# A change to a kernel

A Trainium2 kernel in raw Bass. Each change is traced through the code before it is run; then its result is given, and at the end why.

## The inputs

From the reference program:

~~~python
kernel_name = 'mk_flamingo_gated_d2_seqx_r4_d9bf8c'
~~~

The reference program's inputs, by name, type and shape:

~~~text
x: float32 [8, 512, 256]
ctx_1024: float32 [8, 512, 256]
mask_BxSxS2_ik0: int32 [8, 512, 512]
g_xattn: float32 [2]
g_ffn: float32 [2]
L0_xattn_Wq: float32 [256, 256]
L0_xattn_bq: float32 [256]
L0_xattn_Wk: float32 [256, 256]
L0_xattn_bk: float32 [256]
L0_xattn_Wv: float32 [256, 256]
L0_xattn_bv: float32 [256]
L0_xattn_Wo: float32 [256, 256]
L0_xattn_bo: float32 [256]
L0_ffn_w1: float32 [1024, 256]
L0_ffn_b1: float32 [1024]
L0_ffn_w2: float32 [256, 1024]
L0_ffn_b2: float32 [256]
L1_xattn_Wq: float32 [256, 256]
L1_xattn_bq: float32 [256]
L1_xattn_Wk: float32 [256, 256]
L1_xattn_bk: float32 [256]
L1_xattn_Wv: float32 [256, 256]
L1_xattn_bv: float32 [256]
L1_xattn_qn_scale: float32 [256]
L1_xattn_qn_bias: float32 [256]
L1_xattn_kn_scale: float32 [256]
L1_xattn_kn_bias: float32 [256]
L1_xattn_vn_scale: float32 [256]
L1_xattn_vn_bias: float32 [256]
L1_xattn_Wo: float32 [256, 256]
L1_xattn_bo: float32 [256]
L1_ffn_gate_w: float32 [256, 8]
L1_ffn_gate_b: float32 [8]
L1_ffn_w1: float32 [8, 256, 1024]
L1_ffn_w3: float32 [8, 256, 1024]
L1_ffn_w2: float32 [8, 1024, 256]
~~~

## The kernel

This version passes the check below. Parts that the changes do not touch are left out, as marked.

~~~python
# ... lines 1 to 5 stand in the diff
F32R = mybir.dt.float32r
I32, U32 = mybir.dt.int32, mybir.dt.uint32
ALU, ACT, AX = mybir.AluOpType, mybir.ActivationFunctionType, mybir.AxisListType
P = 128
BATCH, SEQ, D = 8, 512, 256
T = BATCH * SEQ
NT = T // P
TPB = SEQ // P
KC = D // P
H, DH = 16, D // 16
FF = 1024
FC = FF // P
NE, TOPK = 8, 2
BLK = 256
NBLK = T * TOPK // BLK + NE - 1
ROWS = NBLK * BLK
BT = BLK // P
WIDE = D + 2
# ... lines 24 to 26 left out
class Steps:
    def __init__(self, eng, sem):
        self.eng, self.sem, self.base, self.n = eng, sem, 0, 0
    def start(self, base):
        self.base, self.n = base, 0
    def done(self, ins):
        self.n += 1
        ins.then_inc(self.sem, 1)
    def wait(self):
        self.eng.wait_ge(self.sem, self.base + self.n)
def bcast_rows(vector_ap, n):
    return vector_ap.rearrange("(a n) -> a n", a=1).broadcast_to([P, n])
def row(vector_ap):
    return vector_ap.rearrange("(a n) -> a n", a=1)
QK_A, QK_B, FOLD = 6, 5, 4
QK_OWN = DH - QK_A - QK_B
PV_OWN = 7
# ... lines 44 to 50 stand in the diff
        sb = lambda n, s, d=F32: ctx.enter_context(nc.sbuf_tensor("a_" + n, s, d))
        sem = lambda n: ctx.enter_context(nc.semaphore("a_" + n))
        two = lambda n, s, d=F32: [sb(f"{n}{p}", s, d) for p in range(2)]
        wq = sb("wq", [P, KC, D])
        wkv = sb("wkv", [P, KC, 2 * D])
        wo = sb("wo", [P, KC, D])
        bias_row = sb("bias_row", [1, 4 * D])
# ... lines 58 to 63 stand in the diff
        shift = sb("shift", [P, NT])
        cT = two("cT", [P, KC, P])
        xn = two("xn", [P, D])
        xnT = sb("xnT", [P, KC, P])
# ... lines 68 to 96 left out
        ps = ctx.enter_context(nc.psum_tensor("a_ps", [P, 8, 512], F32))
        ps_T, ps_s, ps_q, ps_y = (ps[:, n, 0:D] for n in range(4))
        ps_kv, ps_x, ps_h = (ps[:, n, :] for n in range(4, 7))
        ps_o, ps_e = ps[:, 7, 0:D], ps[:, 7, D:D + PV_OWN * H]
        x_in = [sem(f"x_in{n}") for n in range(3)]
        biases_in, w_in, f_in, g_in, z_out = sem("biases_in"), sem("w_in"), sem("f_in"), sem("g_in"), sem("z_out")
        bias_split, consts, tanh_done = sem("bias_split"), sem("consts"), sem("tanh_done")
        stats_done, rstd_done, shift_done = sem("stats_done"), sem("rstd_done"), sem("shift_done")
        c_in, c_used = [sem(f"c_in{p}") for p in range(2)], sem("c_used")
# ... lines 106 to 120 left out
        heads = lambda a, n: a.rearrange("p (i d j) -> p i d j", i=n, d=DH)
# ... lines 122 to 133 left out
        def wait(eng, semaphore, count):
            if count > 0:
                eng.wait_ge(semaphore, count)
        block = ctx.enter_context(nc.Block())
        @block.sync
        def _(sp):
            xv = x.rearrange("(t p) d -> p t d", p=P)
            k2 = lambda w: w.rearrange("(c p) n -> p c n", p=P)
            cv = ctxT.rearrange("(c p) t -> p c t", p=P)
# ... lines 143 to 153 left out
            sp.dma_start(wkv[:, :, 0:D], k2(Wk)).then_inc(w_in, 16)
            sp.dma_start(wkv[:, :, D:2 * D], k2(Wv)).then_inc(w_in, 16)
            sp.dma_start(wq[:, :, :], k2(Wq)).then_inc(w_in, 16)
            sp.dma_start(wo[:, :, :], k2(Wo)).then_inc(w_in, 16)
            context(1)
            x_part(1)
            sp.dma_start(w1[:, :, :], k2(w1T)).then_inc(f_in, 16)
            sp.dma_start(w2[:, :, :], k2(w2T)).then_inc(f_in, 16)
            sp.dma_start(b1c[:, :], b1).then_inc(f_in, 16)
            sp.dma_start(b2_row[:, :], row(b2)).then_inc(f_in, 16)
            x_part(2)
            for t in range(2, NT):
                context(t)
                if t == TPB:
                    sp.wait_ge(consts, 7)
                    reps = ROWS // P // PER_ZERO
# ... lines 170 to 176 stand in the diff
            pool.dma_start(gl[:, 2:4], bcast_rows(g_ffn, 2)).then_inc(g_in, 16)
            pool.memset(ident_f[:, :], 0.0).then_inc(consts, 1)
            pool.memset(ones3[:, :], 1.0).then_inc(consts, 1)
            pool.memset(half[:, :], -0.5).then_inc(consts, 1)
            pool.wait_ge(consts, 3)
            pool.affine_select(out=ident_f[:, :], in_=ident_f[:, :], compare_op=ALU.not_equal, fill=1.0,
                               base=0, pattern=[[-1, P]], channel_multiplier=1).then_inc(consts, 1)
            pool.memset(ones_h[:, :], 1.0).then_inc(consts, 1)
            pool.memset(blank[:, :, 0:D + 1], 0.0).then_inc(consts, 1)
            pool.memset(blank[:, :, D + 1:WIDE].bitcast(I32), T).then_inc(consts, 1)
            def x_deviations(n):
                tiles = span(PARTS_OF_X[n])
                pool.wait_ge(stats_done, n + 1)
                pool.tensor_tensor(mu_rs[:, 1, tiles], eps_t[:, tiles], half[:, tiles], ALU.pow).then_inc(rstd_done, 1)
                pool.wait_ge(rstd_done, n + 1)
                pool.tensor_tensor(shift[:, tiles], shift[:, tiles], mu_rs[:, 1, tiles], ALU.mult).then_inc(shift_done, 1)
# ... lines 193 to 407 left out
        def _(dve):
            steps = Steps(dve, chain)
            def x_stats(n):
                tiles = PARTS_OF_X[n]
                dve.wait_ge(x_in[n], 16)
                for t in tiles:
                    steps.done(tile_stats(dve, X, stats, t))
                steps.wait()
                for t in tiles:
                    steps.done(dve.bn_aggr(mu_rs[:, :, t], stats[:, t, :]))
# ... lines 418 to 433 stand in the diff
                                             keys(k_sb[t % 2][:, 0:QK_OWN * H], QK_OWN), ALU.mult))
                steps.wait()
                wait(dve, s_ps, t - 1)
                dve.tensor_reduce(own_s[t % 2][:, :], own_qk[:, :].rearrange("p (n d) -> p n d", d=QK_OWN), AX.X, ALU.add)\
                    .then_inc(own_made, 1)
            def largest(t):
# ... lines 440 to 443 left out
                dve.tensor_tensor(sm[:, :].rearrange("p (i j) -> p i j", i=H), s3, wide(mx), ALU.subtract).then_inc(s_ready, 1)
# ... lines 445 to 462 left out
            def update(t):
                dve.wait_ge(y_ps, t + 1)
                dve.scalar_tensor_tensor(out=X[:, t, :], in0=ps_y, scalar=tg[:, 0:1], in1=X[:, t, :],
                                         op0=ALU.mult, op1=ALU.add).then_inc(y_used, 1)
                dve.wait_ge(y_used, t + 1)
                steps.done(tile_stats(dve, X, stats, t))
            def f_update(t):
                dve.wait_ge(f_out, t + 1)
                dve.tensor_tensor(X[:, t, :], ps_y, X[:, t, :], ALU.add).then_inc(f_used, 1)
                dve.wait_ge(f_used, t + 1)
                tile_stats(dve, X, stats, t)
            def f_layernorm(b):
# ... lines 475 to 478 left out
                steps.done(dve.tensor_scalar(shift[:, pair], mu_rs[:, 0, pair], -1.0, None, ALU.mult))
                dve.tensor_scalar(eps_t[:, pair], mu_rs[:, 1, pair], 1e-5, None, ALU.add).then_inc(f_stats, 1)
            def f_low(b):
                dve.wait_ge(x_high, b + 1)
# ... lines 483 to 489 stand in the diff
                if block_of(t, 4) is not None:
                    f_low(block_of(t, 4))
# ... lines 492 to 505 left out
                if t == -2:
                    x_stats(2)
# ... lines 508 to 513 stand in the diff
    return X[:, t, :]
def col(mu_rs, k, t):
    return mu_rs[:, k, t:t + 1] if isinstance(t, int) else mu_rs[:, k, bass.ds(t, 1)]
# ... lines 517 to 521 left out
def layernorm_stats(dve, steps, stats, mu_rs, var_eps, eps, stats_done, tiles):
# ... lines 523 to 525 left out
    dve.tensor_scalar_add(var_eps[:, span(tiles)], mu_rs[:, 1, span(tiles)], eps).then_inc(stats_done, 1)
# ... lines 527 to 532 left out
PARTS = 6
HROWS = PARTS * DH
MROWS = 2
# ... lines 536 to 551 stand in the diff
    return [n for n in range(NT) if split_of(n) == unit]
def group_at(unit):
    return unit // 4 if unit % 4 == 0 and 0 <= unit < NUNITS else None
def maxima_at(unit):
# ... lines 556 to 562 stand in the diff
def bank_m_events(unit):
    early, late = [], []
    if group_at(unit - 5) is not None:
# ... lines 566 to 568 left out
    if group_at(unit + 2) is not None:
        early.append(("rows", group_at(unit + 2)))
    b, u = divmod(unit, UNITS)
    if 1 <= b <= BATCH and u in (3, 4):
# ... lines 573 to 579 stand in the diff
        sem = lambda n: ctx.enter_context(nc.semaphore("x_" + n))
        two = lambda n, s, d=F32: [sb(f"{n}{p}", s, d) for p in range(2)]
        pair = lambda n: [sem(n + "0"), sem(n + "1")]
        QS = two("QS", [HROWS + MROWS, H, SEQ], BF16)
        KS = two("KS", [HROWS + MROWS, H, SEQ], BF16)
# ... lines 585 to 610 stand in the diff
        mx = two("mx", [P, 4, TPB])
        mp = two("mp", [P, TPB, MROWS, 4], BF16)
        rows = sb("rows", [MROWS * 4, SEQ], BF16)
# ... lines 614 to 616 left out
        OTn = sb("OTn", [P, GROUPS, SEQ])
        ones_k = OTn[:, 0, 0:D].bitcast(BF16)
        cT = lambda n: (parts[1][n - 2][:, 0, :, 0:2 * P].bitcast(F32) if 2 <= n < EARLY else cT_two[n % 2][:, :, :])
# ... lines 620 to 636 stand in the diff
        mq_in, mk_in = sem("mq_in"), sem("mk_in")
        q_masked, k_masked = sem("q_masked"), sem("k_masked")
        kv_ps, kv_var, kv_shift, kv_used = (sem(n) for n in ("kv_ps", "kv_var", "kv_shift", "kv_used"))
        xn_done, xT_ps, xT_sb = sem("xn_done"), sem("xT_ps"), sem("xT_sb")
# ... lines 641 to 647 stand in the diff
        st_ready, exp_done, pv_done, o_sb = sem("st_ready"), sem("exp_done"), sem("pv_done"), sem("o_sb")
        UNITS_RUN = range(FIRST_UNIT, LAST_UNIT)
        m_use, m_freed, m_before = {}, {}, {}
        last = None
        for unit in UNITS_RUN:
# ... lines 653 to 655 left out
                    if e[0] in ("spread", "output"):
                        m_freed[e] = len(m_freed) + 2
# ... lines 658 to 663 stand in the diff
            k2 = lambda w: w.rearrange("(c p) n -> p c n", p=P)
            cv = ctxT.rearrange("(c p) t -> p c t", p=P)
            def context(n):
# ... lines 667 to 711 stand in the diff
                sp.dma_start(wo[at, :, :], wo4[j // 2, j % 2]).then_inc(wo_in, 16)
                sp.dma_start(v_scale[at, :], v_s[j]).then_inc(wo_in, 16)
                sp.dma_start(v_shift[at, :], v_b[j]).then_inc(wo_in, 16)
            sp.dma_start(o_row, row(bo)).then_inc(wo_in, 16)
            for unit in UNITS_RUN:
                for n in tiles_at(unit + 4):
# ... lines 718 to 734 stand in the diff
                        keep_part(b, 0)
                    if spread_of(b) == unit:
                        keep_part(b, 1)
# ... lines 738 to 763 stand in the diff
                pool.tensor_tensor(mu_rs[:, 1, tiles], var_eps[:, tiles], half[:, tiles], ALU.pow).then_inc(rstd_done, 1)
            def kv_deviations(n):
# ... lines 766 to 769 left out
                pool.tensor_tensor(nm3[p][:, 1:3], nm3[p][:, 1:3], rs3[p][:, 1:3], ALU.mult).then_inc(kv_shift, 1)
            def q_deviations(n):
# ... lines 772 to 775 left out
                pool.tensor_tensor(nm3[p][:, 0:1], nm3[p][:, 0:1], rs3[p][:, 0:1], ALU.mult).then_inc(q_shift, 1)
            def part_at(n, k):
                b, j = divmod(n, TPB)
                return parts[b % 2][k][:, :, :, j * P:(j + 1) * P].rearrange("p k c n -> p (k c) n")
# ... lines 780 to 806 stand in the diff
                    q_deviations(n)
                if unit == FIRST_UNIT + 4:
# ... lines 809 to 812 left out
                for b, j in k_masks:
                    mask_of_k(b, j)
# ... lines 815 to 821 stand in the diff
                    mm = pe.matmul(bank_of(n), cT(n)[:, c, :], wkv[:, c, :], start=(c == 0), stop=False)
                mm.then_inc(c_used, 1)
                pe.matmul(bank_of(n), ones3[:, :], bias3[:, 1:3, :].rearrange("p k n -> p (k n)"), start=False, stop=True).then_inc(kv_ps, 1)
# ... lines 825 to 830 left out
            def project_q(n):
# ... lines 832 to 835 left out
                pe.matmul(out, ones3[:, :], bias3[:, 0, :], start=False, stop=True).then_inc(q_ps, 1)
            def turn_qk(n):
                pe.wait_ge(q_used, n + 1)
                for k in range(2):
                    for c in range(KC):
                        at = 2 * k + c
                        mm = pe.transpose(bank_of(n)[:, at * P:(at + 1) * P], t_qk(n)[:, k, c * P:(c + 1) * P], ident_f[:, :])
                mm.then_inc(turned, 1)
# ... lines 844 to 850 stand in the diff
                          start=True, stop=True).then_inc(s1_ps, 1)
            def scores(unit, k):
                b, u = divmod(unit, UNITS)
                g, kc = divmod(u, TPB)
                e, h = 4 * unit + k, 4 * g + k
                if unit == 0 and k == 0:
                    pe.wait_ge(full_done, EARLY)
                if u == 0 and k == 0:
                    pe.wait_ge(k_masked, TPB * (b + 1))
                if kc == 0 and k == 0:
                    pe.wait_ge(rows_in, 16 * MROWS * (GROUPS * b + g + 1))
# ... lines 862 to 877 left out
            def bank_m(event):
# ... lines 879 to 904 left out
                else:
                    q = n % TPB
                    for g in range(GROUPS):
# ... lines 908 to 923 stand in the diff
                            turn_qk(n)
                    for m in islice(maxima, 1):
# ... lines 926 to 932 left out
                for n in tiles_at(unit):
                    project_kv(n)
# ... lines 935 to 946 stand in the diff
            def copy_xT(n):
                act.wait_ge(xT_ps, n + 1)
                act.activation(xnT(n), bank_of(n)[:, 0:D], ACT.Copy).then_inc(xT_sb, 1)
            def normalise_kv(n):
# ... lines 951 to 954 left out
                if n > EARLY:
                    act.wait_ge(turned, n)
                act.activation(t_qk(n)[:, 1, :], bank_of(n)[:, 0:D], ACT.Identity, bias=nm[:, 1:2], scale=rs[:, 1:2])
                if b > 2:
                    act.wait_ge(pv_done, UNITS * (b - 2))
                act.activation(V[b % 3][:, j, :, 0:DH].rearrange("p (e c) d -> p c e d", c=2), by_head(bank_of(n)[:, D:2 * D]),
                               ACT.Identity, bias=nm[:, 2:3], scale=rs[:, 2:3]).then_inc(kv_used, 1)
# ... lines 962 to 965 left out
            def part_at(n, k):
                b, j = divmod(n, TPB)
# ... lines 968 to 985 stand in the diff
                if k == 0:
                    wait(act, pv_done, unit - 1)
                act.activation(PT[unit % 2][:, k, :], ps_st[e % 3], ACT.Exp, scale=DH ** -0.5).then_inc(exp_done, 1)
            def copy_o(g):
# ... lines 990 to 992 left out
                act.activation(OT[:, :], ps_o, ACT.Copy).then_inc(o_sb, 1)
            def copy_rows(g):
# ... lines 995 to 1009 stand in the diff
                            middle_part(n)
                    if k == 1:
                        for n in tiles_at(unit - 2):
                            copy_xT(n)
                    if k == 2:
# ... lines 1015 to 1021 stand in the diff
                        if group_at(unit + 2) is not None:
                            copy_rows(group_at(unit + 2))
                        if group_at(unit - 4) is not None:
# ... lines 1025 to 1032 stand in the diff
            def split_bias(whole, remainder, part):
                steps.done(dve.tensor_copy(part(0), whole))
                steps.wait()
                steps.done(dve.tensor_tensor(remainder, whole, part(0), ALU.subtract))
                steps.wait()
# ... lines 1038 to 1043 stand in the diff
                                  ALU.subtract, ALU.mult).then_inc(xn_done, 1)
            def kv_stats(n):
                p = n % 4
# ... lines 1047 to 1054 left out
                dve.tensor_scalar(ve3[p][:, 1:3], mv3[p][:, 1:3, 1], 1e-6, None, ALU.add).then_inc(kv_var, 1)
# ... lines 1056 to 1076 left out
            def split_maxima(g):
# ... lines 1078 to 1083 left out
                dve.scalar_tensor_tensor(out=m[:, :, 1, :], in0=largest, scalar=-1.0, in1=m[:, :, 0, :],
                                         op0=ALU.mult, op1=ALU.subtract).then_inc(max_split, 1)
# ... lines 1086 to 1091 left out
            def divide(g):
                use = m_use["spread", g]
                dve.wait_ge(m_ready, use + 1)
                dve.tensor_tensor(OTn[:, g % GROUPS, :], OT[:, :], ps_m, ALU.mult).then_inc(m_free, 1)
            def output(t):
                use = m_use["output", t]
                dve.wait_ge(m_ready, use + 1)
                dve.scalar_tensor_tensor(out=tile_of(X, t), in0=ps_m[:, 0:D], scalar=tg[:, 1:2], in1=tile_of(X, t),
                                         op0=ALU.mult, op1=ALU.add).then_inc(m_free, 1)
# ... lines 1101 to 1108 stand in the diff
                early, late = bank_m_events(unit)
                if group_at(unit + 2) is not None:
                    split_maxima(group_at(unit + 2))
# ... lines 1112 to 1126 left out
                for what, n in late:
                    if what == "sums":
                        invert_sums(n)
                    elif what == "spread":
# ... lines 1131 to 1137 stand in the diff
                    dve.wait_ge(o_bias, 1)
                    steps.done(dve.tensor_tensor(o_row, o_row, ps_m[0:1, 0:D], ALU.add))
# ... lines 1140 to 1142 left out
                    for g in range(GROUPS):
                        dve.tensor_scalar(wo[:, g, :], wo[:, g, :], v_scale[:, g:g + 1], None, ALU.mult).then_inc(wo_scaled, 1)
def experts(nc, M1, X, tg, ident_f, stats, mu_rs, xs, out):
    gate_w, gate_b, w1, w3, w2 = M1
    with ExitStack() as ctx:
        sb = lambda n, s, d=F32: ctx.enter_context(nc.sbuf_tensor("m_" + n, s, d))
        sem = lambda n: ctx.enter_context(nc.semaphore("m_" + n))
        two = lambda n, s, d=F32: [sb(f"{n}{p}", s, d) for p in range(2)]
# ... lines 1151 to 1154 left out
        ps = ctx.enter_context(nc.psum_tensor("m_ps", [P, 8, 512], F32))
# ... lines 1156 to 1161 left out
        hi_done, lo_done = [sem(f"hi_done{n}") for n in range(3)], [sem(f"lo_done{n}") for n in range(3)]
# ... lines 1163 to 1175 left out
        def low_part(eng, j, p, n):
            eng.wait_ge(hi_done[n], j + 1)
            eng.tensor_tensor(w_lo[p][n][:, :, :], raw[n][:, :, :], w_hi[p][n][:, :, :].bitcast(F32), ALU.subtract)\
                .then_inc(lo_done[n], 1)
        rows = out.rearrange("b s d -> (b s) d")
        with ExitStack() as route:
            sb = lambda n, s, d=F32: route.enter_context(nc.sbuf_tensor("r_" + n, s, d))
            sem_ = lambda n: route.enter_context(nc.semaphore("r_" + n))
# ... lines 1184 to 1198 left out
            full = lambda n, d=F32: sb(n, [P, NT, NE], d)
# ... lines 1200 to 1214 left out
            w_in, consts, iotas = sem_("w_in"), sem_("consts"), sem_("iotas")
# ... lines 1216 to 1234 left out
            def _(pool):
# ... lines 1236 to 1241 left out
                pool.affine_select(out=before_b[:, :], in_=ones_b[:, :], compare_op=ALU.is_gt, fill=0.0,
                                   base=0, pattern=[[1, P]], channel_multiplier=-1).then_inc(consts, 1)
# ... lines 1244 to 1384 left out
        with ExitStack() as run:
            sb = lambda n, s, d=F32: run.enter_context(nc.sbuf_tensor("e_" + n, s, d))
            sem_ = lambda n: run.enter_context(nc.semaphore("e_" + n))
            two = lambda n, s, d=F32: [sb(f"{n}{p}", s, d) for p in range(2)]
# ... lines 1389 to 1589 left out
def layers(nc, x, ctxT, mask, maskT, g_xattn, g_ffn, L0, F0, L1, M1, out):
    kept = nc.dram_tensor("parts", (2, 3, 2, H // 2, DH, 2 * SEQ), BF16, kind="Internal").ap()
    xs = nc.dram_tensor("expert_in", (ROWS, WIDE), F32, kind="Internal").ap()
    with ExitStack() as ctx:
        sb = lambda n, s, d=F32: ctx.enter_context(nc.sbuf_tensor(n, s, d))
        X = sb("X", [P, NT, D])
        tg = sb("tanh_g", [P, 4])
# ... lines 1597 to 1604 stand in the diff
    import concourse.bacc as bacc
    from concourse.bass_utils import run_bass_kernel_spmd
    nc = bacc.Bacc("TRN2", target_bir_lowering=False, num_devices=1)
    arrays = {}
    def dram(name, a):
        a = np.ascontiguousarray(a)
        arrays[f"in_{name}_dram"] = a
        return nc.dram_tensor(f"in_{name}_dram", a.shape, mybir.dt.from_np(a.dtype), kind="ExternalInput").ap()
# ... lines 1613 to 1640 left out
~~~

## The check

Each version is built for the chip and then run in the instruction-level simulator with its race detector on. The run must end, and the outputs must be finite and agree with the reference within bounds. A version can fail by a data race, a semaphore race, a deadlock, NaN or inf, wrong values, a read of memory that it has not written, or a refusal by the build. The simulator fills memory that was never written with NaN and refuses most reads of bytes that still belong to an earlier tile.

## Change 1, to the kernel above

~~~diff
--- before.py
+++ after.py
@@ -1,5 +1,6 @@
 import concourse.bass as bass
 from concourse import mybir
+from collections import namedtuple
 from contextlib import ExitStack
 from itertools import islice
 F32, BF16, F16, F8 = mybir.dt.float32, mybir.dt.bfloat16, mybir.dt.float16, mybir.dt.float8e4
@@ -44,7 +45,8 @@
 PV_POOL = H - PV_OWN
 PAIR = 2 * P
 NPAIR = FC // 2
-def first_layer(nc, x, ctxT, g_xattn, g_ffn, W, F0, X, tg, ident_f, stats, mu_rs, xs_dram):
+Ahead = namedtuple("Ahead", "wq wkv cT scale4 shift4 mask_q mask_k bias3 loaded bias3_in")
+def first_layer(nc, x, ctxT, mask, maskT, g_xattn, g_ffn, W, F0, L1, X, tg, ident_f, stats, mu_rs, xs_dram, ahead):
     Wq, bq, Wk, bk, Wv, bv, Wo, bo = W
     w1T, b1, w2T, b2 = F0
     with ExitStack() as ctx:
@@ -58,6 +60,8 @@
         bias_rest = sb("bias_rest", [1, 4 * D])
         bias_parts = sb("bias_parts", [1, 3, 4 * D], BF16)
         bias3 = sb("bias3", [3, 4 * D], BF16)
+        next_row, next_rest = sb("next_row", [1, 3 * D]), sb("next_rest", [1, 3 * D])
+        next_parts = sb("next_parts", [1, 3, 3 * D], BF16)
         ones3 = sb("ones3", [3, P], BF16)
         eps_t = sb("eps", [P, NT])
         half = sb("half", [P, NT])
@@ -170,7 +174,24 @@
                     sp.dma_start(xs_dram.rearrange("(p r) d -> p (r d)", p=P).rearrange("p (k n) -> p k n", k=reps),
                                  blank[:, :, :].rearrange("p r d -> p (r d)").unsqueeze(1)
                                  .broadcast_to([P, reps, PER_ZERO * WIDE])).then_inc(z_out, 16)
+                if t == TPB + 1:
+                    for n, b in enumerate((L1[1], L1[3], L1[5])):
+                        sp.dma_start(next_row[:, n * D:(n + 1) * D], row(b)).then_inc(biases_in, 16)
+            for n in range(2):
+                sp.dma_start(ahead.cT[n][:, :, :], cv[:, :, n * P:(n + 1) * P]).then_inc(ahead.loaded, 16)
+            sp.dma_start(ahead.wkv[:, :, 0:D], k2(L1[2])).then_inc(ahead.loaded, 16)
+            sp.dma_start(ahead.wkv[:, :, D:2 * D], k2(L1[4])).then_inc(ahead.loaded, 16)
+            sp.dma_start(ahead.wq[:, :, :], k2(L1[0])).then_inc(ahead.loaded, 16)
+            sp.dma_start(ahead.scale4[:, :], L1[6]).then_inc(ahead.loaded, 16)
+            sp.dma_start(ahead.shift4[:, :], L1[7]).then_inc(ahead.loaded, 16)
+            sp.dma_start(ahead.mask_q[:, :], mask[0, 0:P, :]).then_inc(ahead.loaded, 16)
+            sp.dma_start(ahead.mask_k[:, :], maskT[0, 0:P, :]).then_inc(ahead.loaded, 16)
+            sp.wait_ge(bias_split, 2)
+            for n in range(3):
+                sp.dma_start(ahead.bias3[n:n + 1, :, :].rearrange("p k n -> p (k n)"), next_parts[:, n, :]).then_inc(ahead.bias3_in, 16)
             sp.wait_ge(z_out, 16)
+            sp.wait_ge(ahead.loaded, AHEAD)
+            sp.wait_ge(ahead.bias3_in, 3 * 16)
         @block.gpsimd
         def _(pool):
             pool.dma_start(gl[:, 0:2], bcast_rows(g_xattn, 2)).then_inc(g_in, 16)
@@ -418,16 +439,16 @@
                 steps.wait()
                 steps.done(dve.tensor_scalar(shift[:, span(tiles)], mu_rs[:, 0, span(tiles)], -1.0, None, ALU.mult))
                 dve.tensor_scalar(eps_t[:, span(tiles)], mu_rs[:, 1, span(tiles)], 1e-5, None, ALU.add).then_inc(stats_done, 1)
-            def split_biases():
-                dve.wait_ge(biases_in, 4 * 16)
-                part = lambda n: bias_parts[:, n, :]
-                steps.done(dve.tensor_copy(part(0), bias_row[:, :]))
-                steps.wait()
-                steps.done(dve.tensor_tensor(bias_rest[:, :], bias_row[:, :], part(0), ALU.subtract))
-                steps.wait()
-                steps.done(dve.tensor_copy(part(1), bias_rest[:, :]))
-                steps.wait()
-                dve.tensor_tensor(part(2), bias_rest[:, :], part(1), ALU.subtract).then_inc(bias_split, 1)
+            def split_biases(n_in, whole, remainder, parts):
+                dve.wait_ge(biases_in, n_in * 16)
+                part = lambda n: parts[:, n, :]
+                steps.done(dve.tensor_copy(part(0), whole[:, :]))
+                steps.wait()
+                steps.done(dve.tensor_tensor(remainder[:, :], whole[:, :], part(0), ALU.subtract))
+                steps.wait()
+                steps.done(dve.tensor_copy(part(1), remainder[:, :]))
+                steps.wait()
+                dve.tensor_tensor(part(2), remainder[:, :], part(1), ALU.subtract).then_inc(bias_split, 1)
             def own_scores(t):
                 dve.wait_ge(q_copied, t + 1)
                 steps.done(dve.tensor_tensor(own_qk[:, :].rearrange("p (i j d) -> p d i j", i=H, j=H), queries(ps_q[:, 0:QK_OWN * H], QK_OWN),
@@ -483,7 +504,7 @@
                 dve.tensor_tensor(x_lo[:, :, :].rearrange("p c n -> p (c n)"), ps_x,
                                   x_hi[:, :, :].bitcast(F32).rearrange("p c n -> p (c n)"), ALU.subtract).then_inc(x_low, 1)
             x_stats(0)
-            split_biases()
+            split_biases(4, bias_row, bias_rest, bias_parts)
             x_stats(1)
             dve.wait_ge(tanh_done, 1)
             for t in ROUNDS:
@@ -508,6 +529,8 @@
                 if t == -1:
                     dve.wait_ge(w1_high, 1)
                     dve.tensor_tensor(w1_lo[:, :, :], w1[:, :, :], w1_hi[:, :, :].bitcast(F32), ALU.subtract).then_inc(w1_low, 1)
+                if t == NT + 1:
+                    split_biases(7, next_row, next_rest, next_parts)
                 if within(t - 6):
                     f_update(t - 6)
 def tile_of(X, t):
@@ -536,16 +559,17 @@
 GROUPS = H // 4
 VW = DH + 1
 UNITS = GROUPS * TPB
+AHEAD = 9 * 16
 NUNITS = BATCH * UNITS
 EARLY = TPB
 Q_PARTS, K_PARTS = (0, 0, 1, 1, 0, 2), (0, 1, 0, 1, 2, 0)
-FIRST_UNIT, LAST_UNIT = -18, NUNITS + 5
+FIRST_UNIT, LAST_UNIT = -22, NUNITS + 5
 def start_of(n):
-    return FIRST_UNIT if n < EARLY else 4 * n - 30
+    return FIRST_UNIT if n < EARLY else 4 * n - 34 if n < EARLY + 3 else 4 * n - 30
 def split_of(n):
-    return FIRST_UNIT + 4 + n if n < EARLY else start_of(n) + 4
+    return start_of(n) + 4
 def spread_of(b):
-    return split_of(TPB * b + TPB - 1) + 3
+    return split_of(TPB * b + TPB - 1) + (3 if b else 1)
 def tiles_at(unit):
     return [n for n in range(NT) if start_of(n) == unit]
 def splits_at(unit):
@@ -556,7 +580,7 @@
     first = 4 * (unit + 6)
     return [m for m in range(first, first + 4) if 0 <= m < BATCH * H * TPB]
 def masks_at(unit):
-    q_at = lambda b, j: max(FIRST_UNIT, UNITS * (b - 1) - 6 + 4 * j)
+    q_at = lambda b, j: max(FIRST_UNIT + 3, UNITS * (b - 1) - 6 + 4 * j)
     k_at = lambda b, j: UNITS * (b - 1) + 4 * j
     every = [(b, j) for b in range(BATCH) for j in range(TPB)]
     return [e for e in every if q_at(*e) == unit], [e for e in every if k_at(*e) == unit]
@@ -573,7 +597,7 @@
         early.append(("output", TPB * (b - 1) + 2 * (u - 3)))
         late.append(("output", TPB * (b - 1) + 2 * (u - 3) + 1))
     return early, late
-def cross_attention(nc, ctxT, mask, maskT, L1, X, tg, ident_f, stats, mu_rs, kept):
+def cross_attention(nc, ctxT, mask, maskT, L1, X, tg, ident_f, stats, mu_rs, kept, ahead):
     Wq, bq, Wk, bk, Wv, bv, qk_s, qk_b, v_s, v_b, Wo, bo = L1
     with ExitStack() as ctx:
         sb = lambda n, s, d=F32: ctx.enter_context(nc.sbuf_tensor("x_" + n, s, d))
@@ -585,26 +609,22 @@
         V = [sb(f"V{p}", [P, TPB, H, VW]) for p in range(3)]
         bias_q = two("bias_q", [P, TPB, SEQ], BF16)
         bias_k = two("bias_k", [P, TPB, SEQ], BF16)
-        mask_q, mask_k = sb("mask_q", [P, SEQ], I32), sb("mask_k", [P, SEQ], I32)
-        wq = sb("wq", [P, KC, D])
-        wkv = sb("wkv", [P, KC, 2 * D])
+        mask_q, mask_k, wq, wkv, cT_two, bias3 = ahead.mask_q, ahead.mask_k, ahead.wq, ahead.wkv, ahead.cT, ahead.bias3
+        scale4, shift4 = ahead.scale4, ahead.shift4
         wo = sb("wo", [P, GROUPS, D])
-        bias3 = sb("bias3", [3, 3, D], BF16)
         bias3_o = sb("bias3_o", [3, D], BF16)
         ones3 = sb("ones3", [3, P], BF16)
         ident_b = sb("ident_b", [P, P], BF16)
         pick = sb("pick", [P, 4])
-        scale4, shift4 = sb("scale4", [P, 4]), sb("shift4", [P, 4])
         v_scale, v_shift = sb("v_scale", [P, GROUPS]), sb("v_shift", [P, GROUPS])
         var_eps, half = sb("eps", [P, NT]), sb("half", [P, NT])
-        cT_two = two("cT", [P, KC, P])
         x_one, t_one = sb("xn", [P, D]), sb("t", [P, 2, D])
         stats3 = [sb(f"stats3{p}", [P, 3, 6]) for p in range(4)]
         mv3 = [sb(f"mv3{p}", [P, 3, 2]) for p in range(4)]
         ve3 = [sb(f"ve3{p}", [P, 3]) for p in range(4)]
         rs3 = [sb(f"rs3{p}", [P, 3]) for p in range(4)]
         nm3 = [sb(f"nm3{p}", [P, 3]) for p in range(4)]
-        full, rest = sb("full", [P, 4, P]), sb("rest", [P, 4, P])
+        full_one, rest_one = sb("full", [P, 4, P]), sb("rest", [P, 4, P])
         parts = [[sb(f"part{k}{p}", [P, 2, 2, SEQ], BF16) for k in range(3)] for p in range(2)]
         PT = two("PT", [P, 4, SEQ])
         dump = sb("dump", [P, SEQ], BF16)
@@ -620,17 +640,16 @@
         xn = lambda n: PT[1][:, n, D:2 * D] if n < EARLY else x_one[:, :]
         xnT = lambda n: PT[1][:, n, 0:D] if n < EARLY else x_one[:, :]
         t_qk = lambda n: PT[0][:, n, :].rearrange("p (k d) -> p k d", k=2) if n < EARLY else t_one[:, :, :]
-        bias_row, bias_rest = QS[1][0:1, 0:3, :].bitcast(F32), QS[1][0:1, 3:6, :].bitcast(F32)
-        bias_part = lambda n: QS[1][0:1, 6 + 3 * n:9 + 3 * n, 0:D]
+        full = lambda n: PT[1][:, n, :].rearrange("p (k n) -> p k n", k=4) if n < EARLY else full_one[:, :, :]
+        rest = lambda n: PT[0][:, n, :].rearrange("p (k n) -> p k n", k=4) if n < EARLY else rest_one[:, :, :]
         o_row, o_rest = KS[1][0:1, 0, :].bitcast(F32), KS[1][0:1, 1, :].bitcast(F32)
         o_part = lambda n: KS[1][0:1, 2 + n, 0:D]
         ps = ctx.enter_context(nc.psum_tensor("x_ps", [P, 8, 512], F32))
         ps_st = [ps[:, n, :] for n in range(3)]
         ps_o, ps_m, ps_max, ps_p = ps[:, 3, :], ps[:, 4, :], [ps[:, 5, :], ps[:, 6, :]], ps[:, 7, :]
         bank_of = lambda n: ps_st[n - 1] if 0 < n < EARLY else ps_p
-        biases_in, bias_split, bias3_in = sem("biases_in"), sem("bias_split"), sem("bias3_in")
-        o_bias = sem("o_bias")
-        w_in, wo_in = sem("w_in"), sem("wo_in")
+        bias_split, bias3_in = sem("bias_split"), sem("bias3_in")
+        o_bias, wo_in = sem("o_bias"), sem("wo_in")
         consts, consts_v, wo_scaled = (sem(n) for n in ("consts", "consts_v", "wo_scaled"))
         chain, pool_chain, stats_done, rstd_done = sem("chain"), sem("pool_chain"), sem("stats_done"), sem("rstd_done")
         c_in, c_used = pair("c_in"), sem("c_used")
@@ -641,7 +660,7 @@
         q_ps, q_var, q_shift, q_used = (sem(n) for n in ("q_ps", "q_var", "q_shift", "q_used"))
         turned, full_done, hi_done, rest_done, mid_done, lo_done = (sem(n) for n in (
             "turned", "full_done", "hi_done", "rest_done", "mid_done", "lo_done"))
-        spread_in, hi_out, rest_out = sem("spread_in"), sem("hi_out"), sem("rest_out")
+        first_in, spread_in, hi_out, rest_out = sem("first_in"), sem("spread_in"), sem("hi_out"), sem("rest_out")
         s1_ps, s1_used = sem("s1_ps"), sem("s1_used")
         max_split, rows_sb, rows_in = sem("max_split"), sem("rows_sb"), sem("rows_in")
         m_ready, m_free, inverted = sem("m_ready"), sem("m_free"), sem("inverted")
@@ -658,6 +677,7 @@
         def wait(eng, semaphore, count):
             if count > 0:
                 eng.wait_ge(semaphore, count)
+        CONSTS = 12
         block = ctx.enter_context(nc.Block())
         @block.sync
         def _(sp):
@@ -667,45 +687,30 @@
                 wait(sp, c_used, n - 1 if n >= EARLY + 2 else n - 3)
                 sp.dma_start(cT(n), cv[:, :, n * P:(n + 1) * P]).then_inc(c_in[n % 2], 16)
             def load_mask_q(b, j):
-                wait(sp, q_masked, TPB * b + j)
+                sp.wait_ge(q_masked, TPB * b + j)
                 sp.dma_start(mask_q[:, :], mask[b, j * P:(j + 1) * P, :]).then_inc(mq_in, 16)
             def load_mask_k(b, j):
-                wait(sp, k_masked, TPB * b + j)
+                sp.wait_ge(k_masked, TPB * b + j)
                 sp.dma_start(mask_k[:, :], maskT[b, j * P:(j + 1) * P, :]).then_inc(mk_in, 16)
             def keep_part(b, part):
                 sp.wait_ge((hi_done, mid_done, lo_done)[part], TPB * (b + 1))
                 wait(sp, spread_in, 16 * 2 * PARTS * (b - 1))
                 sp.dma_start(kept[b % 2, part].rearrange("k e d n -> (e d) k n"),
                              parts[b % 2][part][:, :, :, :].rearrange("p k c n -> p k (c n)")).then_inc(rest_out if part else hi_out, 16)
-            def spread_part(b, part):
+            def spread_part(b, part, pairs, landed):
                 sp.wait_ge(*((rest_out, 32 * (b + 1)) if part else (hi_out, 16 * (b + 1))))
                 for k, (stack, order) in enumerate(((QS, Q_PARTS), (KS, K_PARTS))):
                     for slot in range(PARTS):
                         if order[slot] == part:
-                            sp.dma_start(stack[b % 2][slot * DH:(slot + 1) * DH, :, :].rearrange("d (e c) n -> d e (c n)", c=2),
-                                         kept[b % 2, part, k].rearrange("e d n -> d e n")).then_inc(spread_in, 16)
-            def place_rows(g):
-                b = g // GROUPS
-                sp.wait_ge(rows_sb, g + 1)
-                heads = slice(4 * (g % GROUPS), 4 * (g % GROUPS) + 4)
-                for r in range(MROWS):
-                    sp.dma_start(QS[b % 2][HROWS + r:HROWS + r + 1, heads, :], rows[4 * r:4 * r + 4, :]).then_inc(rows_in, 16)
-            for n, v in enumerate((bq, bk, bv)):
-                sp.dma_start(bias_row[:, n, :], row(v)).then_inc(biases_in, 16)
-            for n in range(EARLY):
+                            to = stack[b % 2][slot * DH:(slot + 1) * DH, :, :].rearrange("d (e c) n -> d e (c n)", c=2)
+                            sp.dma_start(to[:, pairs, :], kept[b % 2, part, k].rearrange("e d n -> d e n")[:, pairs, :]).then_inc(landed, 16)
+            for n in range(2, EARLY):
                 context(n)
-            sp.dma_start(wkv[:, :, 0:D], k2(Wk)).then_inc(w_in, 16)
-            sp.dma_start(wkv[:, :, D:2 * D], k2(Wv)).then_inc(w_in, 16)
-            sp.dma_start(wq[:, :, :], k2(Wq)).then_inc(w_in, 16)
-            sp.dma_start(scale4[:, :], qk_s).then_inc(w_in, 16)
-            sp.dma_start(shift4[:, :], qk_b).then_inc(w_in, 16)
-            load_mask_q(0, 0)
-            load_mask_k(0, 0)
             sp.wait_ge(consts_v, 2)
             for p in range(2):
                 sp.dma_start(KS[p][HROWS:HROWS + MROWS, :, :],
                              ones_k[HROWS:HROWS + MROWS, :].unsqueeze(1).broadcast_to([MROWS, H, SEQ])).then_inc(wo_in, 16)
-            sp.wait_ge(consts, 3)
+            sp.wait_ge(consts, CONSTS)
             wo4 = Wo.rearrange("(c g k d) n -> k c d g n", c=2, k=2, d=DH)
             for j in range(4):
                 at = slice(32 * j, 32 * j + DH)
@@ -718,17 +723,14 @@
                     if n >= EARLY:
                         context(n)
                 q_masks, k_masks = masks_at(unit + 2)
-                if unit == FIRST_UNIT:
-                    load_mask_q(0, 1)
                 for b, j in q_masks:
-                    load_mask_q(b, j)
+                    if b or j:
+                        load_mask_q(b, j)
                 for b, j in k_masks:
                     if b or j:
                         load_mask_k(b, j)
-                if group_at(unit + 2) is not None:
-                    place_rows(group_at(unit + 2))
                 if unit == -6:
-                    sp.wait_ge(bias_split, 2)
+                    sp.wait_ge(bias_split, 1)
                     sp.dma_start(bias3_o[:, :], KS[1][0:1, 2:5, 0:D]).then_inc(bias3_in, 16)
                 for b in range(BATCH):
                     if spread_of(b) == unit + 1:
@@ -738,26 +740,30 @@
                         keep_part(b, 2)
                         wait(sp, st_ready, UNITS * 4 * (b - 1))
                         if b == 1:
-                            sp.wait_ge(bias3_in, 4 * 16)
+                            sp.wait_ge(bias3_in, 16)
                         for part in range(3):
-                            spread_part(b, part)
+                            spread_part(b, part, slice(0, 2) if b == 0 else slice(0, H // 2), spread_in if b else first_in)
+                        if b == 0:
+                            for part in range(3):
+                                spread_part(0, part, slice(2, H // 2), spread_in)
         @block.gpsimd
         def _(pool):
             steps = Steps(pool, pool_chain)
-            pool.memset(wo[:, :, :], 0.0).then_inc(consts, 1)
-            pool.memset(v_scale[:, :], 0.0).then_inc(consts, 1)
-            pool.memset(v_shift[:, :], 0.0).then_inc(consts, 1)
+            pool.memset(ones3[:, :], 1.0).then_inc(consts, 1)
             pool.memset(half[:, :], -0.5).then_inc(consts, 1)
-            pool.memset(ones3[:, :], 1.0).then_inc(consts, 1)
-            pool.memset(ident_b[:, :], 0.0).then_inc(consts, 1)
-            pool.memset(pick[:, :], 0.0).then_inc(consts, 1)
-            for p in range(3):
-                pool.memset(V[p][:, :, :, DH:VW], 1.0).then_inc(consts, 1)
-            pool.wait_ge(consts, 7)
-            pool.affine_select(out=ident_b[:, :], in_=ident_b[:, :], compare_op=ALU.not_equal, fill=1.0,
-                               base=0, pattern=[[-1, P]], channel_multiplier=1).then_inc(consts, 1)
-            pool.affine_select(out=pick[:, :], in_=pick[:, :], compare_op=ALU.not_equal, fill=1.0,
-                               base=-DH, pattern=[[-32, 4]], channel_multiplier=1).then_inc(consts, 1)
+            def constants():
+                pool.memset(ident_b[:, :], 0.0).then_inc(consts, 1)
+                pool.memset(pick[:, :], 0.0).then_inc(consts, 1)
+                pool.memset(v_scale[:, :], 0.0).then_inc(consts, 1)
+                pool.memset(v_shift[:, :], 0.0).then_inc(consts, 1)
+                pool.memset(wo[:, :, :], 0.0).then_inc(consts, 1)
+                for p in range(3):
+                    pool.memset(V[p][:, :, :, DH:VW], 1.0).then_inc(consts, 1)
+                pool.wait_ge(consts, 4)
+                pool.affine_select(out=ident_b[:, :], in_=ident_b[:, :], compare_op=ALU.not_equal, fill=1.0,
+                                   base=0, pattern=[[-1, P]], channel_multiplier=1).then_inc(consts, 1)
+                pool.affine_select(out=pick[:, :], in_=pick[:, :], compare_op=ALU.not_equal, fill=1.0,
+                                   base=-DH, pattern=[[-32, 4]], channel_multiplier=1).then_inc(consts, 1)
             def x_deviations(n):
                 tiles = span((FIRST, OTHERS)[n])
                 pool.wait_ge(stats_done, n + 1)
@@ -780,27 +786,30 @@
             def remainder(n):
                 pool.wait_ge(hi_done, n + 1)
                 wait(pool, lo_done, n)
-                pool.tensor_tensor(rest[:, :, :], full[:, :, :], part_at(n, 0), ALU.subtract).then_inc(rest_done, 1)
+                pool.tensor_tensor(rest(n), full(n), part_at(n, 0), ALU.subtract).then_inc(rest_done, 1)
             def low_part(n):
                 pool.wait_ge(mid_done, n + 1)
                 wait(pool, spread_in, 16 * 2 * PARTS * (n // TPB - 1))
-                pool.tensor_tensor(part_at(n, 2), rest[:, :, :], part_at(n, 1), ALU.subtract).then_inc(lo_done, 1)
+                pool.tensor_tensor(part_at(n, 2), rest(n), part_at(n, 1), ALU.subtract).then_inc(lo_done, 1)
             def mask_of_q(b, j):
                 n = TPB * b + j
-                pool.wait_ge(mq_in, 16 * (n + 1))
+                pool.wait_ge(*((mq_in, 16 * n) if n else (ahead.loaded, AHEAD)))
                 wait(pool, s1_used, H * TPB * (b - 1))
                 pool.tensor_scalar(bias_q[b % 2][:, j, :], mask_q[:, :], 0.0, NEG, ALU.is_equal, ALU.mult).then_inc(q_masked, 1)
             def mask_of_k(b, j):
                 n = TPB * b + j
-                pool.wait_ge(mk_in, 16 * (n + 1))
+                pool.wait_ge(*((mk_in, 16 * n) if n else (ahead.loaded, AHEAD)))
                 wait(pool, st_ready, UNITS * 4 * (b - 1))
                 pool.tensor_scalar(bias_k[b % 2][:, j, :], mask_k[:, :], 0.0, NEG, ALU.is_equal, ALU.mult).then_inc(k_masked, 1)
             x_deviations(0)
+            constants()
             for unit in UNITS_RUN:
                 for n in splits_at(unit - 2):
-                    low_part(n)
+                    if n >= EARLY:
+                        low_part(n)
                 for n in splits_at(unit - 1):
-                    remainder(n)
+                    if n >= EARLY:
+                        remainder(n)
                 for n in tiles_at(unit - 1):
                     kv_deviations(n)
                 for n in tiles_at(unit - 3):
@@ -815,7 +824,7 @@
         @block.tensor
         def _(pe):
             def project_kv(n):
-                pe.wait_ge(c_in[n % 2], 16 * max(2, n // 2 + 1))
+                wait(pe, c_in[n % 2], 16 * (n // 2))
                 if n >= EARLY:
                     pe.wait_ge(full_done, n if n > EARLY else 1)
                 for c in range(KC):
@@ -844,7 +853,9 @@
             def scores_for_maximum(m):
                 b, i = divmod(m, H * TPB)
                 h, q = divmod(i, TPB)
-                if i == 0:
+                if m == 0:
+                    pe.wait_ge(first_in, 16 * 2 * PARTS)
+                elif i == 0 or m == 16:
                     pe.wait_ge(spread_in, 16 * 2 * PARTS * (b + 1))
                 wait(pe, s1_used, m - 1)
                 pe.matmul(ps_max[m % 2], QS[b % 2][0:HROWS, h, q * P:(q + 1) * P], KS[b % 2][0:HROWS, h, :],
@@ -908,16 +919,16 @@
                         pe.matmul(ps_m[:, 0:D], OTn[:, g, q * P:(q + 1) * P], wo[:, g, :], start=(g == 0), stop=False)
                     mm = pe.matmul(ps_m[:, 0:D], ones3[:, :], bias3_o[:, :], start=False, stop=True)
                 mm.then_inc(m_ready, 1)
-            pe.wait_ge(w_in, 5 * 16)
-            pe.wait_ge(bias3_in, 3 * 16)
-            pe.wait_ge(consts, 12)
+            pe.wait_ge(ahead.loaded, AHEAD)
+            pe.wait_ge(ahead.bias3_in, 3 * 16)
+            pe.wait_ge(consts, 1)
             for unit in UNITS_RUN:
                 maxima = iter(maxima_at(unit))
                 early, late = bank_m_events(unit)
                 for k in range(4):
                     if 0 <= unit < NUNITS:
                         scores(unit, k)
-                    if k == 1:
+                    if k == (1 if unit >= 0 else 0):
                         for n in tiles_at(unit - 2):
                             turn_x(n)
                         for n in tiles_at(unit - 4):
@@ -935,12 +946,13 @@
                 for e in late:
                     bank_m(e)
                 if unit == -8:
+                    pe.wait_ge(consts, CONSTS)
                     pe.wait_ge(wo_in, 15 * 16)
                     for g in range(GROUPS):
                         mm = pe.matmul(ps_m[0:1, 0:D], v_shift[:, g:g + 1], wo[:, g, :], start=(g == 0), stop=(g == GROUPS - 1))
                     mm.then_inc(o_bias, 1)
                 if unit == 0:
-                    pe.wait_ge(bias3_in, 4 * 16)
+                    pe.wait_ge(bias3_in, 16)
                     pe.wait_ge(wo_scaled, GROUPS)
         @block.scalar
         def _(act):
@@ -968,18 +980,19 @@
                 return parts[b % 2][k][:, :, :, j * P:(j + 1) * P].rearrange("p k c n -> p (k c) n")
             def scale_and_shift(n):
                 act.wait_ge(turned, n + 1)
-                wait(act, rest_done, n)
+                if n > EARLY:
+                    act.wait_ge(rest_done, n)
                 for k in range(4):
-                    a = act.activation(full[:, k, :], bank_of(n)[:, k * P:(k + 1) * P], ACT.Identity,
+                    a = act.activation(full(n)[:, k, :], bank_of(n)[:, k * P:(k + 1) * P], ACT.Identity,
                                        bias=shift4[:, k:k + 1], scale=scale4[:, k:k + 1])
                 a.then_inc(full_done, 1)
             def high_part(n):
                 act.wait_ge(full_done, n + 1)
                 wait(act, spread_in, 16 * 2 * PARTS * (n // TPB - 1))
-                act.activation(part_at(n, 0), full[:, :, :], ACT.Copy).then_inc(hi_done, 1)
+                act.activation(part_at(n, 0), full(n), ACT.Copy).then_inc(hi_done, 1)
             def middle_part(n):
                 act.wait_ge(rest_done, n + 1)
-                act.activation(part_at(n, 1), rest[:, :, :], ACT.Copy).then_inc(mid_done, 1)
+                act.activation(part_at(n, 1), rest(n), ACT.Copy).then_inc(mid_done, 1)
             def exp(unit, k):
                 e = 4 * unit + k
                 act.wait_ge(st_ready, e + 1)
@@ -995,15 +1008,20 @@
                 act.wait_ge(m_ready, m_use["rows", g] + 1)
                 wait(act, rows_in, 16 * MROWS * g)
                 act.activation(rows[:, :], ps_m.bitcast(BF16)[0:MROWS * 4, 0:SEQ], ACT.Copy).then_inc(rows_sb, 1)
-            act.wait_ge(bias_split, 1)
-            for n in range(3):
-                act.dma_start(bias3[n:n + 1, :, :], bias_part(n)).then_inc(bias3_in, 16)
-            act.wait_ge(w_in, 5 * 16)
+            def place_rows(g):
+                b = g // GROUPS
+                act.wait_ge(rows_sb, g + 1)
+                heads = slice(4 * (g % GROUPS), 4 * (g % GROUPS) + 4)
+                for r in range(MROWS):
+                    act.dma_start(QS[b % 2][HROWS + r:HROWS + r + 1, heads, :], rows[4 * r:4 * r + 4, :]).then_inc(rows_in, 16)
+            act.wait_ge(ahead.loaded, AHEAD)
             for unit in UNITS_RUN:
                 for k in range(4):
                     if 0 <= unit < NUNITS:
                         exp(unit, k)
                     if k == 0:
+                        if group_at(unit + 1) is not None:
+                            place_rows(group_at(unit + 1))
                         for n in splits_at(unit - 1):
                             high_part(n)
                         for n in splits_at(unit - 2):
@@ -1015,7 +1033,8 @@
                         for n in tiles_at(unit - 3):
                             normalise_q(n)
                         for n in splits_at(unit):
-                            scale_and_shift(n)
+                            if n >= EARLY:
+                                scale_and_shift(n)
                     if k == 3:
                         for n in tiles_at(unit - 1):
                             normalise_kv(n)
@@ -1025,8 +1044,6 @@
                             copy_o(group_at(unit - 4))
         @block.vector
         def _(dve):
-            dve.memset(ps_o, 0.0).then_inc(consts_v, 1)
-            dve.memset(ones_k[HROWS:HROWS + MROWS, :], 1.0).then_inc(consts_v, 1)
             steps = Steps(dve, chain)
             def x_stats(n):
                 layernorm_stats(dve, steps, stats, mu_rs, var_eps, 1e-5, stats_done, (FIRST, OTHERS)[n])
@@ -1038,6 +1055,20 @@
                 steps.done(dve.tensor_copy(part(1), remainder))
                 steps.wait()
                 dve.tensor_tensor(part(2), remainder, part(1), ALU.subtract).then_inc(bias_split, 1)
+            def part_at(n, k):
+                return parts[0][k][:, :, :, n * P:(n + 1) * P].rearrange("p k c n -> p (k c) n")
+            def scale_and_shift(n):
+                dve.wait_ge(turned, n + 1)
+                for k in range(4):
+                    d = dve.tensor_scalar(full(n)[:, k, :], bank_of(n)[:, k * P:(k + 1) * P], scale4[:, k:k + 1], shift4[:, k:k + 1],
+                                          ALU.mult, ALU.add)
+                d.then_inc(full_done, 1)
+            def remainder(n):
+                dve.wait_ge(hi_done, n + 1)
+                dve.tensor_tensor(rest(n), full(n), part_at(n, 0), ALU.subtract).then_inc(rest_done, 1)
+            def low_part(n):
+                dve.wait_ge(mid_done, n + 1)
+                dve.tensor_tensor(part_at(n, 2), rest(n), part_at(n, 1), ALU.subtract).then_inc(lo_done, 1)
             def normalise(n):
                 wait(dve, q_ps, n if n > EARLY else 0)
                 dve.tensor_scalar(xn(n), tile_of(X, n), col(mu_rs, 0, n), col(mu_rs, 1, n),
@@ -1101,8 +1132,8 @@
                 dve.wait_ge(m_free, m_freed["output", t])
                 tile_stats(dve, X, stats, t)
             x_stats(0)
-            dve.wait_ge(biases_in, 3 * 16)
-            split_bias(bias_row, bias_rest, bias_part)
+            dve.memset(ps_o, 0.0).then_inc(consts_v, 1)
+            dve.memset(ones_k[HROWS:HROWS + MROWS, :], 1.0).then_inc(consts_v, 1)
             dve.wait_ge(rstd_done, 1)
             for unit in UNITS_RUN:
                 maxima = iter(maxima_at(unit))
@@ -1131,7 +1162,17 @@
                         divide(n)
                     elif what == "output":
                         output(n)
-                if unit == FIRST_UNIT + 3:
+                if unit == FIRST_UNIT + 4:
+                    dve.wait_ge(ahead.loaded, AHEAD)
+                    for n in range(EARLY):
+                        scale_and_shift(n)
+                        if n > 1:
+                            remainder(n - 2)
+                    for n in range(EARLY - 2, EARLY):
+                        remainder(n)
+                        low_part(n - 2)
+                    for n in range(EARLY - 2, EARLY):
+                        low_part(n)
                     x_stats(1)
                     dve.wait_ge(rstd_done, 2)
                 if unit == -8:
@@ -1597,8 +1638,12 @@
         ident_f = sb("ident_f", [P, P])
         stats = sb("stats", [P, NT, 6])
         mu_rs = sb("mu_rs", [P, 2, NT])
-        first_layer(nc, x, ctxT, g_xattn, g_ffn, L0, F0, X, tg, ident_f, stats, mu_rs, xs)
-        cross_attention(nc, ctxT, mask, maskT, L1, X, tg, ident_f, stats, mu_rs, kept)
+        ahead = Ahead(sb("next_wq", [P, KC, D]), sb("next_wkv", [P, KC, 2 * D]), [sb(f"next_cT{p}", [P, KC, P]) for p in range(2)],
+                      sb("next_scale", [P, 4]), sb("next_shift", [P, 4]), sb("next_mask_q", [P, SEQ], I32),
+                      sb("next_mask_k", [P, SEQ], I32), sb("next_bias3", [3, 3, D], BF16),
+                      ctx.enter_context(nc.semaphore("next_loaded")), ctx.enter_context(nc.semaphore("next_bias3_in")))
+        first_layer(nc, x, ctxT, mask, maskT, g_xattn, g_ffn, L0, F0, L1, X, tg, ident_f, stats, mu_rs, xs, ahead)
+        cross_attention(nc, ctxT, mask, maskT, L1, X, tg, ident_f, stats, mu_rs, kept, ahead)
         experts(nc, M1, X, tg, ident_f, stats, mu_rs, xs, out)
 def kernel(**inputs):
     import numpy as np
~~~

### Trace

1. Hunks in order.
 - Import of `namedtuple`; new tuple `Ahead`.
 - `first_layer`: new signature; `next_row`, `next_rest`, `next_parts`.
 - First layer `sync`: three bias loads at `t == TPB + 1`, nine loads on `ahead.loaded`, three on `ahead.bias3_in`, closing waits.
 - `split_biases` takes parameters and is called again at `t == NT + 1`.
 - Schedule: `AHEAD = 144`, `FIRST_UNIT = -22`, new `start_of`, `split_of`, `spread_of` and `q_at`.
 - `cross_attention`: buffers come from `ahead`; `full(n)` and `rest(n)` alias `PT` for n < 4; semaphores `biases_in` and `w_in` go, `first_in` comes.
 - `sync`: `load_mask_*`, `spread_part` in two slices, early loads only for n = 2, 3; `place_rows` moves to the `scalar` queue.
 - `gpsimd`: `ones3` and `half` memsets first, then `x_deviations(0)`, then `constants()`.
 - `tensor`: c_in counts, consts counts, the first_in wait.
 - `scalar` and `vector`: the early split work moves to DVE.

2. Counts on `ahead.loaded`. Two cT, two wkv, wq, scale4, shift4, mask_q and mask_k make 9 DMAs, so 144 = `AHEAD`. L1 unpacks as Wq, bq, Wk, bk, Wv, bv, qk_s, qk_b, so indices 0 to 7 fit. `sp.wait_ge(ahead.loaded, AHEAD)` closes them before the next layer starts.

3. `biases_in`: four loads give 64, three more give 112 = 7 * 16. Can the later three feed the wait for 64? They are issued after `context(5)`, whose c_used gate lies in lines left out. DVE rounds run at least up to t = NT + 5 because `f_update(t - 6)` must reach NT - 1, so round NT + 1 exists. `bias_split` reaches 2 and SP, whose other loads are already issued, can wait for it.

4. Space. The outer tensors add 2048 + 4096 + 2048 + 32 + 4096 + 1536 = 13856 bytes per partition. The second layer gives the same bytes back. The first layer also gains 3072 + 3072 + 4608. Totals for the first layer and for `experts` cannot be formed from the printed lines.

5. Schedule. start_of: -22 for n = 0..3, then -18, -14, -10, -2, 2. Splits: -18 for n = 0..3, then -14, -10, -6, 2. spread_of(0) = -17 and spread_of(1) = 5. Maxima begin at unit -6, and batch 1 begins at unit 10. Middle trip: tile 5 is loaded at unit -18 and projected at -14. The last batches keep `4 * n - 30`.

6. Masks. q_at for batch 0 gives -19, -18, -14, -10, and SP issues (0, 1) at unit -20 after `sp.wait_ge(q_masked, 1)`. Pool adds that at unit -19 without needing SP. Load n contributes the nth 16 on mq_in, matching `16 * n`. The mask counts hold.

7. Spread. Each `spread_part` set over three parts issues 12 DMAs. first_in gets 192 and spread_in gets 192 for b = 0. Maxima 0 to 15 use heads 0 to 3, that is pairs 0 and 1, covered by `slice(0, 2)`; `m == 16` then waits on spread_in for 192. This closes.

8. Early split aliases. `full(n)` overwrites `PT[1][:, n, :]`, which held xn and xnT; DVE waits for `turned`, which follows q_used and q_ps, hence the reads of xnT. `rest(n)` overwrites t_qk(n) in PT[0], whose last reader is `turn_qk`. remainder(n) waits hi_done, which ACT raises after full_done; low_part(n) waits mid_done, raised after rest_done. DVE's reads of its own results are thus fenced through ACT. `tensor_scalar` takes fp32 [P, 1] scalars and one PSUM input, which is legal.

9. Pool prologue. Before the change, `pool.wait_ge(consts, 7)` stood ahead of `x_deviations(0)`. The memset of `half` was the fourth increment, so that wait covered it. Now the order is `pool.memset(ones3...)`, `pool.memset(half[:, :], -0.5).then_inc(consts, 1)`, then `x_deviations(0)`. Inside it stand `pool.wait_ge(stats_done, n + 1)` and `pool.tensor_tensor(mu_rs[:, 1, tiles], var_eps[:, tiles], half[:, tiles], ALU.pow)`.

10. Does anything order the write of `half` before this read? stats_done is raised by DVE after `x_stats(0)`, which takes nothing from Pool's memset. `pool.wait_ge(consts, 4)` stands in `constants()`, called afterwards. The hunk runs up to the stats_done wait and the next printed line is the read, so no unseen wait lies between. `half` is this layer's own buffer; the first layer's is another.

11. Does Pool's program order suffice? The Trainium skill's GPSIMD engine page says consecutive Pool instructions are no barrier between Q7 cores and that completion gates only what waits on the semaphore. The hazard it measures is across cores; here each core reads its own partitions, so silicon may give right bytes. Yet the kernel fences such a read: the first layer has `pool.wait_ge(rstd_done, n + 1)` between a Pool write and a Pool read of mu_rs, elementwise on the same partitions, and this layer keeps a `pool_chain` for Pool's own steps. A detector that orders only through waits sees a write and a read of `half` unordered.

12. c_in. Tiles 2 and 4 both raise c_in[0]. PE now waits `16 * (n // 2)`: 0 for tile 0, 16 for tile 2, 32 for tile 4. SP issues tile 4 in unit -22 after c_used >= 1, which tile 0's matmul gives with no c_in wait. The old wait of 32 on tile 0 proved tile 2 landed first. SP's waits on consts_v and consts prove nothing about it.

13. So tile 4's increments may mix into PE's wait for 16 on tile 2. The Trainium skill's DMA page says two DMAs in flight sharing one semaphore can fill each other's count. Tile 2 is issued long before, so in time it probably has landed, but nothing orders this. Tiles 3 and 5 are safe: SP passes q_masked >= 1 at unit -20, and Pool reached unit -19 only after the four kv tiles.

14. `pe.wait_ge(consts, 1)` covers the ones3 memset, and CONSTS = 2 + 5 + 3 + 2 = 12. place_rows on ACT follows rows_sb from ACT with a wait, so the DMA source is fenced.

15. Weighing. Two orderings were lost: the consts wait before Pool reads `half`, and the c_in count for tile 2. The `half` access comes first, in the layer's prologue, and lacks its wait on every schedule; the c_in overlap comes second. Both values would usually be right in time, so only a strict detector catches them. The forecast is a data race on `half`, with a semaphore race on c_in[0] as runner-up.

Verdict before the run: it fails with a data race (chance of passing: 24 in 100).

### Result

The version failed with a data race.

~~~text
RaceCondition: Single-core race (core 0)
READ(x_half) without proper synchronization with prior op WRITE(x_half) which is Pool instruction #182, but this READ is only synchronized with Pool instructions through #180.
Prior Instruction I-5764 :  PL Memset out=[dt.float32@x_half_set:[[32, 128], [1, 32]]] mode=Const constant=3204448256  update:S[x_consts]++1
Current Instruction I-5766 :  PL TensorTensor wait:S[x_stats_done]>=1 out=[dt.float32@mu_rs_set+32:[[64, 128], [1, 4]]] in=[dt.float32@x_eps_set:[[32, 128], [1, 4]], dt.float32@x_half_set:[[32, 128], [1, 4]]] op=AluOpType.pow  update:S[x_rstd_done]++1
~~~

## Trying a fix

Step 10 names it: `x_half_set` is written by Memset I-5764, `x_consts` += 1, and read by I-5766, which waits only on `x_stats_done`. Two increments cover `ones3` and `half`, so Pool must wait for 2. Step 13's `c_in` slip is mended in SP's `context`.

~~~diff
--- before.py
+++ after.py
@@ -685,5 +685,5 @@
             cv = ctxT.rearrange("(c p) t -> p c t", p=P)
             def context(n):
-                wait(sp, c_used, n - 1 if n >= EARLY + 2 else n - 3)
+                wait(sp, c_used, n - 1 if n >= EARLY else n - 3)
                 sp.dma_start(cT(n), cv[:, :, n * P:(n + 1) * P]).then_inc(c_in[n % 2], 16)
             def load_mask_q(b, j):
@@ -802,4 +802,5 @@
                 wait(pool, st_ready, UNITS * 4 * (b - 1))
                 pool.tensor_scalar(bias_k[b % 2][:, j, :], mask_k[:, :], 0.0, NEG, ALU.is_equal, ALU.mult).then_inc(k_masked, 1)
+            pool.wait_ge(consts, 2)
             x_deviations(0)
             constants()
~~~

Count 2 puts the `half` memset before every Pool read of it. Tile 4 now waits for `c_used` 3, after PE's wait for tile 2. A hidden deadlock is the main risk: DVE's early `low_part` needs ACT's `middle_part` at unit -16, but ACT reaches `normalise_kv(4)` at -17, which likely needs DVE's statistics from after that block. That weighs heavily. Chance of passing: 30 in 100.

The patched version deadlocked.

~~~text
DeadlockException: Deadlock detected!
simulate(): machine quiescent with 37 timeline(s) still parked — deadlock:
  core 0 I-11056: parked on SemWait { wait: SyncWait { sync_type: semaphore, id: 179, ant_name: Some("x_kv_shift"), wait_mode: sem_ge_imm, wait_value: Some(5), wait_reg: None }, receive_overhead_ns: 8 }
  core 0 I-11057: parked on DeviceAcquire { device: Engine { engine: Activation, component: WAIT_STAGE }, role: OTHER, parts: DeviceParts { mask: 65535, mode: 0 } }
  core 0 I-11059: parked on DeviceAcquire { device: Engine { engine: Activation, component: WAIT_STAGE }, role: OTHER, parts: DeviceParts { mask: 65535, mode: 0 } }
  core 0 I-11061: parked on DeviceAcquire { device: Engine { engine: Activation, component: WAIT_STAGE }, role: OTHER, parts: DeviceParts { mask: 65535, mode: 0 } }
[cut]
~~~

### A second try, on top of the first

The first fault is gone; a deadlock it hid now shows. I-11056 is parked on `x_kv_shift` for 5, which fits ACT's `normalise_kv(4)`, at k == 3 of unit -17. So `high_part` of tiles 0 to 3, at k == 0, has passed and DVE is in its block of unit -18. There `low_part(0)` waits for `mid_done` 1, but ACT calls `middle_part(0)` at unit -16, behind the parked call. The shift is Pool's, from statistics that DVE likely takes in unit -17, so the circle closes. Moving `low_part` into DVE's block and split 0 to 3 all at -18 brought it about. ACT must run the four early `middle_part` calls before `normalise_kv(4)`: after `high_part` in unit -17. This keeps DVE's early split. The cut entries are not needed.

~~~diff
--- before.py
+++ after.py
@@ -1026,6 +1026,10 @@
                         for n in splits_at(unit - 1):
                             high_part(n)
+                        for n in splits_at(unit - 1):
+                            if n < EARLY:
+                                middle_part(n)
                         for n in splits_at(unit - 2):
-                            middle_part(n)
+                            if n >= EARLY:
+                                middle_part(n)
                     if k == 1:
                         for n in tiles_at(unit - 2):
~~~

DVE's `remainder(0)` needs only `hi_done` 1 and precedes `scale_and_shift(3)`, so all four `high_part` calls finish; each `middle_part` then needs only its `rest_done` count, and `remainder(3)` waits on nothing later than `mid_done` 1. Every early call still runs once, with unchanged totals. The risk is a further race or parked wait in left-out lines around the new schedule, now reached for the first time. Chance of passing: 66 in 100.

The patched version passed the check.

The patched version passed, so the run bears out the cycle through `mid_done`; it was not run on a chip. The patch cures the deadlock by order: each early `middle_part` now follows its `high_part` in unit -17. That its circle closes at DVE's statistics rests in part on left-out lines. The `context` change gives up an overlap: tile 4's load now waits for tile 2's projection, and tile 5's for tile 3's. No run tested it alone, so no run proves its need; for tile 4 it rests on the order in the code.

## Why change 1 failed

The first message turns on one rule: Pool issue order alone does not order a Pool write before a Pool read. Before the change, `pool.wait_ge(consts, 7)` stood before `x_deviations(0)`. Ten single increments stood ahead of it, and the memset of `half` was the fourth, so 7 covered it.

The Trainium skill's GPSIMD page names stale bytes when a different core wrote them. Both operands start at partition 0 and span 128 partitions, so each core reads its own share. By that page this pair is likely only the checker's objection (not run).

The second fault has its own rule: engines run their streams in program order, so a wait must not need an event that stands, in another engine's stream, behind a wait for something that this engine makes only later. Before the change Pool made the remainders and low parts, so DVE never waited for ACT's `middle_part` and could go on to tile 4's statistics.

The trace in hindsight. The forecast of a data race on `half` was right, by the real cause. Steps 9 to 11 decided it.

Step 15 is incomplete: "Two orderings were lost" omits the deadlock that the second run showed. Step 8 closed the fences of the early split without running their order against the start of tile 4. The printed `project_kv` already ties that tile to `full_done` from the same DVE block, so its statistics cannot precede the block.

Step 15's "only a strict detector catches them" is false for `c_in`: the Trainium skill's DMA page reports stale data from a shared semaphore.

The `c_in` fault of steps 12 and 13 is absent from the patched version: tile 4 waits for `c_used` 3, tile 2's increment. The runs settle `half` and the deadlock; none reported on `c_in`. Step 13's safety of tiles 3 and 5 leans on left-out lines.

To carry over. When a Pool prologue is reordered so that one early wait moves into a later helper, list every buffer which that wait covered, and check that each Pool read still follows a semaphore wait that covers its writer. The check asks this, or an explicit drain in its place, of every such pair; the hazard that the skill page measured is a read of what a different core wrote. When work moves to another engine, walk both engines' program order for a circle of waits.
